# A change to a kernel

A Trainium2 kernel in raw Bass. Each change is traced through the code before it is run; then its result is given, and at the end why.

## The inputs

From the reference program:

~~~python
kernel_name = 'mk_decoder_postln_d1_seqx_r2_44c2c3'
~~~

The reference program's inputs, by name, type and shape:

~~~text
x: float32 [2, 1024, 512]
ctx_1024: float32 [2, 2048, 512]
L0_attn_Wq: float32 [512, 512]
L0_attn_bq: float32 [512]
L0_attn_Wk: float32 [512, 512]
L0_attn_bk: float32 [512]
L0_attn_Wv: float32 [512, 512]
L0_attn_bv: float32 [512]
L0_attn_Wo: float32 [512, 512]
L0_attn_bo: float32 [512]
L0_xattn_wq: float32 [512, 512]
L0_xattn_wk: float32 [512, 512]
L0_xattn_wv: float32 [512, 512]
L0_xattn_wo: float32 [512, 512]
L0_xattn_bo: float32 [512]
L0_ffn_router_w: float32 [512, 8]
L0_ffn_router_b: float32 [8]
L0_ffn_w1: float32 [8, 512, 1024]
L0_ffn_b1: float32 [8, 1024]
L0_ffn_w2: float32 [8, 1024, 512]
L0_ffn_b2: float32 [8, 512]
~~~

## The kernel

This version passes the check below. Parts that the changes do not touch are left out, as marked.

~~~python
import numpy as np
from contextlib import ExitStack
import concourse.bass as bass
from concourse import mybir
F32 = mybir.dt.float32
F32R = mybir.dt.float32r
I32 = mybir.dt.int32
U32 = mybir.dt.uint32
ALU = mybir.AluOpType
ACT = mybir.ActivationFunctionType
AX = mybir.AxisListType
P = 128
B, T, M, D = 2, 1024, 2048, 512
H, DH = 16, 32
HG = P // DH
NG = H // HG
NC = D // P
NT = T // P
NTOK = B * T
MT = M // P
HALF = 512
NH = T // HALF
E, F, TOPK = 8, 1024, 2
NF = F // P
CAP = -(-5 * NTOK * TOPK // (4 * E))
NS = CAP // P
SLOTS = E * CAP
TABLES = 4
SCALE = float(DH) ** -0.5
EPS = 1e-5
STK = 3 * DH
SHIFT = 2
RSQRT_MAGIC = 0x5F3759DF
class Engine:
    def __init__(self, handle, sem):
        self.handle, self.sem, self.count, self.queue, self.seen = handle, sem, 0, [], {}
    def wait(self, *tokens):
        for token in tokens:
            if token is None:
                continue
            sem, value = token
            if self.seen.get(id(sem), 0) < value:
                self.seen[id(sem)] = value
                self.queue.append((None, (sem, value), {}, None, 0))
    def quiet(self, fn, *args, **kw):
        self.queue.append((fn, args, kw, None, 0))
    def run(self, fn, *args, **kw):
        self.count += 1
        self.queue.append((fn, args, kw, self.sem, 1))
        return (self.sem, self.count)
    def then(self, fn, *args, **kw):
        if self.count:
            self.wait((self.sem, self.count))
        return self.run(fn, *args, **kw)
    def dma(self, stream, out, in_, **kw):
        stream.count += 16
        self.queue.append((self.handle.dma_start, (out, in_), kw, stream.sem, 16))
        return (stream.sem, stream.count)
    def indirect(self, stream, **kw):
        stream.count += 16
        self.queue.append((self.handle.indirect_dma_start, (), kw, stream.sem, 16))
        return (stream.sem, stream.count)
    def last(self):
        return (self.sem, self.count) if self.count else None
    def emit(self):
        for fn, args, kw, sem, by in self.queue:
            if fn is None:
                self.handle.wait_ge(*args)
            elif sem is None:
                fn(*args, **kw)
            else:
                fn(*args, **kw).then_inc(sem, by)
class Stream:
    def __init__(self, sem):
        self.sem, self.count = sem, 0
    def all(self):
        return (self.sem, self.count) if self.count else None
def program(nc, t):
    ctx = ExitStack()
    with ctx:
        def sem(name):
            return ctx.enter_context(nc.semaphore(name))
# ... lines 83 to 89 left out
        def stream(name):
            streams.append(Stream(sem(name)))
            return streams[-1]
        def streams_of(name, n):
            return [stream(f"{name}{i}") for i in range(n)]
        def sb(scope, name, shape, dt=F32):
            return scope.enter_context(nc.sbuf_tensor(name, shape, dt))
        V, S, G = nc.vector, nc.scalar, nc.gpsimd
        q_parts = nc.dram_tensor("q_parts", (B, H, 2, DH, T), F32).ap()
        k_parts = nc.dram_tensor("k_parts", (B, H, 2, DH, M), F32).ap()
        v_rows = nc.dram_tensor("v_rows", (B, NG, P, MT, P), F32).ap()
        one_row_parts = nc.dram_tensor("one_row_parts", (SHIFT, M), F32).ap()
        x1_rows = nc.dram_tensor("x1_rows", (NTOK, D), F32).ap()
        x2_rows = nc.dram_tensor("x2_rows", (NTOK + P, D), F32).ap()
        y_rows = nc.dram_tensor("y_rows", (NTOK + P, D), F32).ap()
        slot_tables = [nc.dram_tensor(f"slot_table{i}", (SLOTS + P, 2), F32).ap() for i in range(TABLES)]
        pairs = [ctx.enter_context(nc.psum_tensor(f"banks{2 * i}", [P, 2, HALF], F32)) for i in range(4)]
        bank_free = [None] * 8
        def bank(i):
            return pairs[i // 2][:, i % 2, :]
        def accumulate(out, operands, start=True, stop=True):
            for n, (lhsT, rhs) in enumerate(operands):
                first, last = start and n == 0, stop and n == len(operands) - 1
                issue = pe.run if n == len(operands) - 1 else pe.quiet
                done = issue(nc.tensor.matmul, out, lhsT, rhs, start=first, stop=last)
            return done
        identity = sb(ctx, "identity", [P, P])
        same_head = sb(ctx, "same_head", [P, P])
        head_of = sb(ctx, "head_of", [P, HG])
        earlier = sb(ctx, "earlier", [P, P])
        ones = sb(ctx, "ones", [P, P])
        expert_no = sb(ctx, "expert_no", [P, E])
        expert_base = sb(ctx, "expert_base", [P, E])
        router_bias = sb(ctx, "router_bias", [P, E])
        router_w = sb(ctx, "router_w", [P, NC, E])
        token_no = sb(ctx, "token_no", [P, B * NT])
        empty_row = sb(ctx, "empty_row", [P, 1])
        dump_slot = sb(ctx, "dump_slot", [P, 1])
        stats = sb(ctx, "stats", [P, 6])
        mean_var = sb(ctx, "mean_var", [P, NT, 2])
        rs_a, rs_b, rs_y = (sb(ctx, f"rsqrt_{n}", [P, NT]) for n in ("a", "b", "y"))
        const_in = stream("const_in")
        for tile, src in ((identity, t["identity"]), (same_head, t["same_head"]), (head_of, t["head_of"]),
                          (earlier, t["earlier"]), (ones, t["ones"]), (expert_no, t["expert_no"]),
                          (expert_base, t["expert_base"]), (token_no, t["token_no"]),
                          (dump_slot, t["dump_slot"]), (empty_row, t["empty_row"])):
            pool.dma(const_in, tile[:, :], src)
        pool.dma(const_in, router_bias[:, :], t["L0_ffn_router_b"].partition_broadcast(P))
        pool.dma(const_in, router_w[:, :, :], t["L0_ffn_router_w"].rearrange("(c p) e -> p c e", p=P))
        scratch_init = stream("scratch_init")
        for table in slot_tables:
            pool.dma(scratch_init, table, t["table_init"])
        pool.dma(scratch_init, x2_rows[NTOK:, :], t["zeros"])
        pool.dma(scratch_init, y_rows[NTOK:, :], t["zeros"])
        class Shelf:
            def __init__(self, at):
                self.at = at
            def __call__(self, name, shape, dt=F32):
                tensor = nc.alloc_sbuf_tensor_at(name, shape, dt, offset=self.at)
                size = 4 * int(np.prod(shape[1:]))
                self.at += -(-size // 32) * 32
                assert self.at <= nc.sbuf_top, name
                return tensor
        def rsqrt_of_variances(n):
            var, a, b, y = mean_var[:, 0:n, 1], rs_a[:, 0:n], rs_b[:, 0:n], rs_y[:, 0:n]
            dve.then(V.tensor_scalar, a, var, EPS, None, ALU.add)
            dve.then(V.tensor_scalar, y.bitcast(I32), a.bitcast(I32), 1, None, ALU.logical_shift_right)
            dve.then(V.tensor_scalar, y.bitcast(I32), y.bitcast(I32), -1.0, float(RSQRT_MAGIC), ALU.mult, ALU.add)
            dve.then(V.tensor_scalar, a, a, -0.5, None, ALU.mult)
            for _ in range(4):
                dve.then(V.tensor_tensor, b, y, y, ALU.mult)
                dve.then(V.tensor_tensor, b, b, a, ALU.mult)
                done = dve.then(V.scalar_tensor_tensor, y, b, 1.5, y, ALU.add, ALU.mult)
            return done
        def tile_statistics(row, n):
            dve.then(V.bn_stats, stats[:, :], row)
            return dve.then(V.bn_aggr, mean_var[:, n, :], stats[:, :])
        def normalise(out, row, n):
            return dve.run(V.tensor_scalar, out, row, mean_var[:, n, 0:1], rs_y[:, n:n + 1],
                           ALU.subtract, ALU.mult)
        def join(*extra):
            ends = [x.last() for x in engines] + [s.all() for s in streams] + list(extra)
            for engine in engines:
                engine.wait(*ends)
        HT = NT // NH
        b1c = sb(ctx, "b1c", [P, E, NF])
        table = sb(ctx, "table", [P, TABLES, E * NS, 2])
        tok = sb(ctx, "tok", [P, E * NS], U32)
        max4 = sb(ctx, "max4", [P, NT, HG, M // HALF])
        neg_max = sb(ctx, "neg_max", [P, NT, HG])
        max_hi = sb(ctx, "max_hi", [P, NT, HG], F32R)
        max_parts = sb(ctx, "max_parts", [P, NT, SHIFT, HG])
        TAIL_BYTES = 53504
        tail_base = (nc.sbuf_top - TAIL_BYTES) // 32 * 32
        loop_base = -(-nc.sbuf_base // 32) * 32
        put = Shelf(loop_base)
        NP = 4
        k_stack, q_stack = [put("k_stack0", [P, HG, M], F32R)], [put("q_stack0", [P, HG, T], F32R)]
        v_grp = [put(f"v_grp{i}", [P, MT, P]) for i in range(2)]
        probs = [put(f"probs{i}", [P, HG, HALF]) for i in range(NP)]
        shift_rows = put("shift_rows", [SHIFT * HG, T], F32R)
        context_base = put.at
        q_stack.append(put("q_stack1", [P, HG, T], F32R))
        k_stack.append(put("k_stack1", [P, HG, M], F32R))
        assert put.at <= tail_base
        put = Shelf(tail_base)
# ... lines 196 to 208 left out
        before = put("before", [P, HT + 1, E])
        slot_i = put("slot_i", [P, B * NT, TOPK], U32)
        entry = put("entry", [P, B * NT, TOPK, 2])
        put = Shelf(context_base)
        w_parts = {"k": [put(f"wk_{p}", [P, NC, D], F32R) for p in ("hi", "lo")],
# ... lines 214 to 241 left out
        def split(hi, lo, src, *ready):
            act.wait(*ready)
            rounded = act.run(S.activation, hi, src, ACT.Copy)
            dve.wait(rounded, *ready)
            return dve.run(V.tensor_tensor, lo, src, hi.bitcast(F32), ALU.subtract)
        def three_passes(left, right):
            return [(a, b_) for c in range(NC) for a, b_ in ((left[0][:, c], right[0][:, c]),
                                                             (left[0][:, c], right[1][:, c]),
                                                             (left[1][:, c], right[0][:, c]))]
        def columns(parts, cols):
            return [part[:, :, cols] for part in parts]
        def transpose_tile(i, row):
            for c in range(NC):
                issue = pe.run if c == NC - 1 else pe.quiet
                done = issue(nc.tensor.transpose, bank(i)[:, c * P:(c + 1) * P], row[:, c * P:(c + 1) * P],
                             identity[:, :])
            return done
        class Ring:
            def __init__(self, *banks):
                self.banks, self.turn = banks, 0
            def __call__(self):
                i = self.banks[self.turn % len(self.banks)]
                self.turn += 1
                pe.wait(bank_free[i])
                return i
        def together(main, beside, beside_units, first, last):
            done = 0
            for i, _ in enumerate(main):
                while done < min(beside_units, beside_units * (i + 1 - first) // (last - first)):
                    next(beside, None)
                    done += 1
            for _ in beside:
                pass
        def snapshot():
            return [x.last() for x in engines] + [s.all() for s in streams]
# ... lines 277 to 281 left out
        MCH = M // HALF
# ... lines 283 to 285 left out
        def load_chunk(m):
            if m < len(chunks):
                sp.wait(raw_free[m % 2])
                raw_ready[m] = sp.dma(raw_in[m % 2], raw[m % 2][:, :, :], chunks[m].rearrange("(c p) n -> p c n", p=P))
        def split_chunk(m, c):
            if m < len(chunks):
                hi, lo = src_parts[m % 2]
                chunk_ready[m] = raw_free[m % 2] = split(hi[:, c, :], lo[:, c, :], raw[m % 2][:, c, :],
                                                         raw_ready[m], chunk_used.get(m - 2))
        w_raw["k"] = raw[1]
        w_loaded, w_ready, w_used = {}, {}, {}
        def load_weight(name, src, tile, *free):
            sp.wait(*free)
            w_loaded[name] = sp.dma(w_in[name], tile[:, :, :], t[src].rearrange("(c p) n -> p c n", p=P))
        def split_weight(name, source, c):
            hi, lo = w_parts[name]
            w_ready[name] = split(hi[:, c, :], lo[:, c, :], source[:, c, :], w_loaded[name], w_used.get(name))
        load_chunk(0)
        load_weight("k", "wk_t", w_raw["k"])
# ... lines 305 to 310 left out
        tile_set = dve.run(V.memset, max_hi[:, :, :].bitcast(F32), 1.0)
        assert P * NT * HG == SHIFT * M
        ones_set = dve.run(V.memset, v_half[:, :, :, P:P + 1], 1.0)
        for c in range(NC):
# ... lines 315 to 323 left out
        def fetch_x(b, h):
            if b < B:
                sp.wait(x1_out[h].all(), x_used.get(h))
                loaded = sp.dma(x_in[h], x_nat[h][:, :, :], t["x"][b][h * HALF:(h + 1) * HALF, :]
                                .rearrange("(n p) d -> p n d", p=P))
                pool.wait(loaded, bias_ready)
                for k in range(HT):
                    x_ready[b, h] = pool.run(G.tensor_tensor, x_nat[h][:, k, :], x_nat[h][:, k, :],
                                             bias_rows["o"][:, :], ALU.add)
        sp.wait(tile_set)
        sp.dma(ones_out, one_row_parts.rearrange("r (p n) -> (r p) n", n=NT * HG),
               max_hi[:, :, :].rearrange("p n j -> p (n j)").bitcast(F32))
        fetch_x(0, 0)
        fetch_x(0, 1)
        parts_turn = 0
        def store_parts(i, done, dest):
            nonlocal parts_turn
            s = parts_turn % 2
            parts_turn += 1
            hi, lo = out_parts[s]
            bank_free[i] = stored = split(hi[:, :], lo[:, :], bank(i), done, part_out[s].all())
            sp.wait(stored)
            for part, tile in enumerate((hi, lo)):
                sp.dma(part_out[s], dest[:, part], tile[:, :].bitcast(F32))
# ... lines 348 to 352 left out
        def linear_attention_sums(b):
            for h in range(NH):
# ... lines 355 to 358 left out
                for n in range(HT):
                    x_tile = columns(src, slice(n * P, (n + 1) * P))
                    pe.wait(w_ready["k"])
                    i = main_bank()
# ... lines 363 to 369 left out
                    if m == 0 and n == 0:
                        for c in range(NC):
                            split_weight("v", w_raw["v"], c)
                    yield
                    pe.wait(w_ready["v"])
                    i = main_bank()
# ... lines 376 to 386 left out
                    split_chunk(m + 1, n)
                    yield
                for g in range(NG):
                    s = g % 2
                    pe.wait(w_ready["q"])
                    i = main_bank()
                    done = chunk_used[m] = accumulate(
                        bank(i), three_passes(columns(w_parts["q"], slice(g * P, (g + 1) * P)), src))
                    dve.wait(done, low_free[s])
                    below = dve.run(V.tensor_scalar, low[s][:, :], bank(i), bq_col[:, g:g + 1], 0.0, ALU.add, ALU.min)
                    act.wait(below)
                    act.run(S.activation, low[s][:, :], low[s][:, :], ACT.Exp)
                    above = bank_free[i] = act.run(S.activation, pre[s][:, :], bank(i), ACT.Relu,
                                                   bias=bq_col[:, g:g + 1])
                    dve.wait(above, q_used.get(h), w_ready["q"])
                    queries_ready[b, h] = low_free[s] = dve.run(V.tensor_tensor, q_t[:, g, h * HALF:(h + 1) * HALF],
                                                            pre[s][:, :], low[s][:, :], ALU.add)
                    yield
                    if g == 0:
                        pe.wait(keys_ready, ones_set)
                        for gg in range(NG):
# ... lines 408 to 412 left out
                            if h == 0:
                                bank_free[i] = dve.run(V.tensor_copy, kv_part[:, gg, :], bank(i)[:, 0:P + 1])
                            else:
                                bank_free[i] = dve.run(V.tensor_tensor, kv_part[:, gg, :], bank(i)[:, 0:P + 1],
                                                       kv_part[:, gg, :], ALU.add)
                        if h == NH - 1:
                            dve.wait(bank_free[i], kv_used[0], const_in.all())
                            for gg in range(NG):
                                dve.run(V.tensor_tensor, kv[:, gg, 0:P], kv_part[:, gg, 0:P], same_head[:, :], ALU.mult)
                                kv_ready[b] = dve.run(V.tensor_scalar, kv[:, gg, P:P + HG], head_of[:, :],
                                                      kv_part[:, gg, P:P + 1], None, ALU.mult)
                        if m == B * NH - 1:
                            load_weight("k", "xwk_t", xw_raw["k"], keys_used[0])
                            load_weight("v", "xwv_t", xw_raw["v"], keys_used[0])
                        yield
                    elif m == B * NH - 1:
                        for c in range(NC):
# ... lines 430 to 432 left out
        SUM_UNITS = NH * (2 * HT + NG + 1)
        def attention_rows(b):
            att_ready, att_used, att_t_ready, att_t_used = {}, {}, {}, [None]
            x1_ready, x1_t_ready = {}, {}
            def heads_of_tile(n):
                pe.wait(kv_ready[b], queries_ready[b, n // HT])
                dve.wait(att_used.get(n - 2))
                for pair in range(NG // 2):
                    i = side_bank()
# ... lines 442 to 445 left out
                    both = bank(i)[:, 0:2 * (P + HG)].rearrange("p (k w) -> p k w", k=2)
                    hs = slice(pair * 2 * HG, (pair + 1) * 2 * HG)
                    dve.wait(done)
                    dve.run(V.tensor_scalar, den[:, hs].rearrange("p (k h) -> p k h", k=2),
# ... lines 450 to 459 left out
            def transpose_heads(n):
                pe.wait(att_ready[n], const_in.all())
                i = side_bank()
                done = att_used[n] = transpose_tile(i, att[n % 2])
                act.wait(done, att_t_used[0])
                att_t_ready[n] = bank_free[i] = act.run(
                    S.activation, att_t[:, :, :].rearrange("p g n -> p (g n)"), bank(i), ACT.Copy)
            def project(n):
                rows = x_nat[n // HT][:, n % HT, :]
                pe.wait(att_t_ready[n], w_loaded["o"])
                i = side_bank()
                done = att_t_used[0] = accumulate(bank(i), [(att_t[:, g, :], wo[:, g, :]) for g in range(NG)])
                dve.wait(done, x_ready[b, n // HT])
                bank_free[i] = dve.run(V.tensor_tensor, rows, bank(i), rows, ALU.add)
                tile_statistics(rows, n % HT)
            def stage(n):
                if 2 <= n:
                    project(n - 2)
                if 1 <= n <= NT:
                    transpose_heads(n - 1)
                if n < NT:
                    heads_of_tile(n)
            def layernorm(h):
                dve.wait(rsqrt_of_variances(HT))
                for k in range(HT):
                    x1_ready[h] = normalise(x_nat[h][:, k, :], x_nat[h][:, k, :], k)
                sp.wait(x1_ready[h])
                first = b * T + h * HALF
                sp.dma(x1_out[h], x1_rows[first:first + HALF, :].rearrange("(n p) d -> p n d", p=P), x_nat[h][:, :, :])
            def transpose_x1(h, k):
                for k in (k, k + 1):
                    pe.wait(x1_ready[h])
                    i = side_bank()
                    done = x_used[h] = transpose_tile(i, x_nat[h][:, k, :])
                    act.wait(done, x1_t_used[0])
                    x1_t_ready[h] = bank_free[i] = act.run(S.activation, x1_t[:, :, k * P:(k + 1) * P],
                                                           bank(i).rearrange("p (c n) -> p c n", c=NC), ACT.Copy)
            def queries(h, g):
                pe.wait(x1_t_ready[h], w_loaded["xq"])
                i = side_bank()
                done = x1_t_used[0] = accumulate(bank(i), [(wxq[:, c, g * P:(g + 1) * P], x1_t[:, c, :])
                                                           for c in range(NC)])
                store_parts(i, done, q_parts[b, g * HG:(g + 1) * HG, :, :, h * HALF:(h + 1) * HALF])
            for n in range(HT + 2):
                stage(n)
                yield
            layernorm(0)
            stage(HT + 2)
            yield
            transpose_x1(0, 0)
            stage(HT + 3)
            yield
            transpose_x1(0, 2)
            fetch_x(b + 1, 0)
            stage(HT + 4)
            yield
            queries(0, 0)
            stage(HT + 5)
            yield
            layernorm(1)
            for g in range(1, NG):
                queries(0, g)
                yield
            for k in (0, 2):
                transpose_x1(1, k)
                yield
            fetch_x(b + 1, 1)
            for g in range(NG):
                queries(1, g)
                yield
        x1_t_used = [None]
        ROW_UNITS = NT + 2 + NG - 1 + 2 + NG
        def context(b):
            for mc in range(MCH):
# ... lines 534 to 537 left out
                for u in range(NG):
                    i = main_bank()
                    done = accumulate(bank(i), three_passes(columns(w_parts["k"], slice(u * P, (u + 1) * P)), src))
                    store_parts(i, done, k_parts[b, u * HG:(u + 1) * HG, :, :, mc * HALF:(mc + 1) * HALF])
                    yield
                    s = u % 2
                    i = main_bank()
                    done = chunk_used[m] = accumulate(
                        bank(i), three_passes(columns(src, slice(u * P, (u + 1) * P)), w_parts["v"]))
                    act.wait(done, v_out[s].all(), low_free[s])
                    copied = bank_free[i] = act.run(S.activation, pre[s][:, :], bank(i), ACT.Copy)
# ... lines 549 to 551 left out
                    split_chunk(m + 1, u)
                    yield
        CONTEXT_UNITS = MCH * 2 * NG
        assert HT == NC == NG == HALF // P
        for _ in linear_attention_sums(0):
# ... lines 557 to 561 left out
        if True:
            groups = [(b, g) for b in range(B) for g in range(NG)]
            KCH = M // HALF
# ... lines 565 to 571 left out
            def load_k(n, c, free=None):
                if n >= len(groups) or c >= KCH:
                    return
                b, g = groups[n]
                src = k_parts[b, g * HG:(g + 1) * HG, :, :, c * HALF:(c + 1) * HALF]
                dst = k_stack[n % 2][:, :, c * HALF:(c + 1) * HALF].bitcast(F32)
                sp.wait(free)
                sp.dma(k_in[n % 2][c], dst[0:2 * DH], src.rearrange("j l r m -> (l r) j m"))
                k_ready[n, c] = sp.dma(k_in[n % 2][c], dst[2 * DH:STK], src[:, 0].rearrange("j r m -> r j m"))
            def load_q(n, h, free=None):
                if n >= len(groups):
                    return
                b, g = groups[n]
                src = q_parts[b, g * HG:(g + 1) * HG, :, :, h * HALF:(h + 1) * HALF]
                dst = q_stack[n % 2][:, :, h * HALF:(h + 1) * HALF].bitcast(F32)
                sp.wait(free)
                sp.dma(q_in[n % 2][h], dst[0:DH], src[:, 0].rearrange("j r m -> r j m"))
                q_ready[n, h] = sp.dma(q_in[n % 2][h], dst[DH:STK], src.rearrange("j l r m -> (l r) j m"))
            def load_v(n, free=None):
                if n >= len(groups):
                    return
                b, g = groups[n]
                sp.wait(free)
                v_ready[n] = sp.dma(v_in[n % 2], v_grp[n % 2][:, :, :], v_rows[b, g])
            NUM, DEN = 6, 7
            next_score_bank, next_s_bank = Ring(0, 1, 2), Ring(3, 4, 5)
            def max_pass(n, ring):
                ks, qs = k_stack[n % 2], q_stack[n % 2]
                for mc in range(KCH):
                    pe.wait(k_ready[n, mc])
                    for nt in range(NT):
                        pe.wait(q_ready[n, nt * P // HALF])
                        for j in range(HG):
# ... lines 605 to 608 left out
                            bank_free[i] = dve.run(V.reduce_max, max4[:, nt, j, mc:mc + 1], bank(i), AX.X)
                            yield
            shift_taken = [None]
            PREPARE_UNITS = KCH * NT * HG + 2
            def prepare(n, ring):
                yield from max_pass(n, ring)
                dve.wait(shift_taken[0])
                dve.then(V.tensor_reduce, neg_max[:, :, :], max4[:, :, :, :], AX.X, ALU.max)
                dve.then(V.tensor_scalar, neg_max[:, :, :], neg_max[:, :, :], -1.0, None, ALU.mult)
                dve.then(V.tensor_copy, max_hi[:, :, :], neg_max[:, :, :])
                dve.then(V.tensor_copy, max_parts[:, :, 0, :], max_hi[:, :, :].bitcast(F32))
                parts_ready = dve.then(V.tensor_tensor, max_parts[:, :, 1, :], neg_max[:, :, :],
                                       max_hi[:, :, :].bitcast(F32), ALU.subtract)
                yield
                yield
                pe.wait(parts_ready)
                for h in range(NH):
                    i = ring()
                    for q in range(HALF // P):
                        nt = h * (HALF // P) + q
                        done = accumulate(bank(i)[0:SHIFT * HG, q * P:(q + 1) * P],
                                          [(max_parts[:, nt, :, :].rearrange("p l j -> p (l j)"), identity[:, :])])
                    act.wait(done, shift_in[(n - 1) % 2].all())
                    rows = bank_free[i] = act.run(S.activation, shift_rows[:, h * HALF:(h + 1) * HALF],
                                                  bank(i)[0:SHIFT * HG, :], ACT.Copy)
                shift_taken[0] = done
                sp.wait(rows, q_free[n % 2])
                for part in range(SHIFT):
                    shift_ready[n] = sp.dma(shift_in[n % 2], q_stack[n % 2][STK + part:STK + part + 1, :, :].bitcast(F32),
                                            shift_rows[part * HG:(part + 1) * HG, :].bitcast(F32))
# ... lines 639 to 643 left out
            def one_rows(n):
                for j in range(HG):
                    ones_ready[n] = sp.dma(ones_in, k_stack[n][STK:STK + SHIFT, j, :].bitcast(F32), one_row_parts)
            def first_group():
                load_q(0, 0)
                load_k(0, 0)
                for i, _ in enumerate(prepare(0, side_bank)):
                    if i == 0:
                        load_q(0, 1)
                        one_rows(0)
                    if i % (NT * HG) == NT:
                        load_k(0, 1 + i // (NT * HG))
                    yield
                load_v(0)
            sp.wait(*attention_end)
# ... lines 659 to 663 left out
            def fetch_rows(b, hh):
                ys = y_nat[hh]
                sp.wait(x2_out[hh].all(), rows_used.get(hh))
                y_ready = sp.dma(y_in[hh], ys[:, :, :], x1_rows[(b * NT + hh * HT) * P:(b * NT + (hh + 1) * HT) * P, :]
                                 .rearrange("(n p) d -> p n d", p=P))
                pool.wait(y_ready, xwo_ready)
                for k in range(HT):
                    rows_ready[b, hh] = pool.run(G.tensor_tensor, ys[:, k, :], ys[:, k, :], xbo_row[:, :], ALU.add)
            def project_rows(b, hh, chunks):
                ys = y_nat[hh]
                for k in range(HT):
# ... lines 675 to 682 left out
                    if NG - 1 in chunks:
                        tile_statistics(ys[:, k, :], k)
                    yield
            def rows_of(b, hh):
                ys = y_nat[hh]
                yield from project_rows(b, hh, [NG - 1])
                dve.wait(rsqrt_of_variances(HT))
                x2_ready = [normalise(ys[:, k, :], ys[:, k, :], k) for k in range(HT)]
                sp.wait(x2_ready[-1])
                first = (b * NT + hh * HT) * P
                for rows in (x2_rows, y_rows):
                    sp.dma(x2_out[hh], rows[first:first + HT * P, :].rearrange("(n p) d -> p n d", p=P), ys[:, :, :])
                yield
                x2_t_ready, x2_t_free = [None] * HT, [None] * HT
                def transpose_rows(k):
                    pe.wait(x2_ready[k])
                    i = next_s_bank()
                    for c in range(NC):
                        issue = pe.run if c == NC - 1 else pe.quiet
                        done = issue(nc.tensor.transpose, bank(i)[:, c * P:(c + 1) * P],
                                     ys[:, k, c * P:(c + 1) * P], identity[:, :])
                    rows_used[hh] = done
                    act.wait(done, x2_t_free[k - 2] if k >= 2 else None)
                    x2_t_ready[k] = bank_free[i] = act.run(
                        S.activation, x2_t[k % 2][:, :, :].rearrange("p c n -> p (c n)"), bank(i), ACT.Copy)
                def logits(k):
                    pe.wait(x2_t_ready[k])
                    i = next_s_bank()
                    x2_t_free[k] = done = accumulate(bank(i)[:, 0:E], [(x2_t[k % 2][:, c, :], router_w[:, c, :])
                                                                      for c in range(NC)])
                    dve.wait(done)
                    bank_free[i] = dve.run(V.tensor_tensor, lg[:, k, :], bank(i)[:, 0:E], router_bias[:, :], ALU.add)
                transpose_rows(0)
                transpose_rows(1)
                yield
                for k in range(HT):
                    logits(k)
                    if k + 2 < HT:
                        transpose_rows(k + 2)
                    yield
                def per_tile(x):
                    return x[:, :].unsqueeze(2).to_broadcast([P, HT, E])
                def per_expert(x):
                    return x[:, :].unsqueeze(1).to_broadcast([P, HT, E])
                def third(x, k):
                    return x[:, :, k:k + 1].to_broadcast([P, HT, E])
# ... lines 729 to 731 left out
                ex_ready = act.run(S.activation, ex8[:, :, :], lg[:, :, :], ACT.Exp)
                yield
                dve.wait(ex_ready)
                dve.then(V.reduce_sum, col["sum"][:, :], ex8[:, :, :], AX.X)
                dve.then(V.reciprocal, col["r"][:, :], col["sum"][:, :])
                dve.wait(dve.then(V.tensor_tensor, pr[:, :, :], ex8[:, :, :], per_tile(col["r"]), ALU.mult))
                for k in range(HT):
                    top_done = dve.run(V.max, top8[:, k, :], pr[:, k, :])
# ... lines 740 to 747 left out
                for k in range(HT):
                    before_ready = dve.then(V.tensor_tensor, before[:, k + 1, :], before[:, k, :], ms[:, k, :],
                                            ALU.add)
                yield
                pe.wait(before_ready)
                i = next_s_bank()
                for k in range(HT):
                    ranks_done = accumulate(bank(i)[:, k * E:(k + 1) * E],
                                            [(earlier[:, :], ms[:, k, :]), (ones[:, :], before[:, k, :])])
                rank = bank(i)[:, 0:HT * E].rearrange("p (n e) -> p n e", n=HT)
                dve.then(V.tensor_tensor, col["s"][:, :], top8[:, :, 0], top8[:, :, 1], ALU.add)
                dve.then(V.tensor_scalar, col["s"][:, :], col["s"][:, :], 1e-9, None, ALU.max)
                dve.then(V.reciprocal, col["r"][:, :], col["s"][:, :])
                dve.wait(ranks_done)
                dve.run(V.tensor_scalar, kp[:, :, :], rank, float(CAP), None, ALU.is_lt)
                bank_free[i] = dve.then(V.tensor_tensor, sv[:, :, :], rank, per_expert(expert_base), ALU.add)
                tiles = slice(b * NT + hh * HT, b * NT + (hh + 1) * HT)
                for k, oh in enumerate((oh0, oh1)):
                    dve.then(V.tensor_tensor, picked[:, :, :], oh[:, :, :], sv[:, :, :], ALU.mult)
                    dve.then(V.reduce_sum, col["slot"][:, :], picked[:, :, :], AX.X)
                    dve.then(V.tensor_tensor, picked[:, :, :], oh[:, :, :], kp[:, :, :], ALU.mult)
                    dve.then(V.reduce_sum, col["k"][:, :], picked[:, :, :], AX.X)
                    dve.then(V.tensor_scalar, col["slot"][:, :], col["slot"][:, :], dump_slot[:, :], None,
                             ALU.subtract)
                    dve.then(V.tensor_tensor, col["slot"][:, :], col["slot"][:, :], col["k"][:, :], ALU.mult)
                    dve.then(V.tensor_scalar, col["slot"][:, :], col["slot"][:, :], dump_slot[:, :], None, ALU.add)
                    dve.then(V.tensor_copy, slot_i[:, tiles, k], col["slot"][:, :])
                    dve.run(V.tensor_tensor, entry[:, tiles, k, 1], top8[:, :, k], col["r"][:, :], ALU.mult)
                    entry_ready = dve.run(V.tensor_copy, entry[:, tiles, k, 0], token_no[:, tiles])
                pool.wait(entry_ready, scratch_init.all())
                for n in range(tiles.start, tiles.stop):
                    for k in range(TOPK):
                        which = (n % 2) * TOPK + k
                        pool.wait(table_out[which].all())
                        pool.indirect(table_out[which], out=slot_tables[which],
                                      out_offset=bass.IndirectOffsetOnAxis(ap=slot_i[:, n, k:k + 1], axis=0),
                                      in_=entry[:, n, k, :], in_offset=None)
                yield
            sides = []
            def side():
                while sides:
                    try:
                        next(sides[0])
                        return
                    except StopIteration:
                        sides.pop(0)
            divisions = []
            PIECE = HALF // 8
            def divide(pieces):
                nonlocal divided
                for _ in range(min(pieces, len(divisions))):
                    copied, b, g, h, q = divisions.pop(0)
                    dve.wait(copied, heads_free.get((h, g)))
                    cols = slice(q * PIECE, (q + 1) * PIECE)
                    dve.run(V.reciprocal, den_c[:, cols], den_c[:, cols])
                    divided = heads_ready[h, g, q * PIECE // P] = dve.then(
                        V.tensor_tensor, heads_t[:, g, h * HALF + q * PIECE:h * HALF + (q + 1) * PIECE],
                        num_c[:, cols], den_c[:, cols], ALU.mult)
                    if q == HALF // PIECE - 1:
                        if g == NG - 2:
                            sides.append(project_rows(b, h, list(range(NG - 1))))
                        if g == NG - 1:
                            sides.append(rows_of(b, h))
            pending = []
            clock = 0
            def denominators(until):
                while pending and pending[0][0] <= until:
                    _, q, summed, mt, b, g, h = pending.pop(0)
                    pe.wait(summed)
                    if mt == 1:
                        pe.wait(bank_free[DEN])
                    for j in range(HG):
                        den_done = accumulate(bank(DEN)[j * DH:(j + 1) * DH, :],
                                              [(ones[:, 0:DH], probs[q][:, j, :])],
                                              start=mt == 1, stop=mt == MT - 1)
                    probs_free[q] = (den_done,)
                    if mt == MT - 1:
                        act.wait(den_done, divided)
                        bank_free[DEN] = copied = act.run(S.activation, den_c[:, :], bank(DEN), ACT.Copy)
                        divisions.extend((copied, b, g, h, q) for q in range(HALF // PIECE))
            divided = None
            for n, (b, g) in enumerate(groups):
                ks, qs, vs = k_stack[n % 2], q_stack[n % 2], v_grp[n % 2]
                ahead = prepare(n + 1, next_s_bank) if n + 1 < len(groups) else None
                todo = PREPARE_UNITS if ahead else 0
                steps = [(h, mt) for h in range(NH) for mt in range(MT)]
                FIRST, LAST = (0 if n else 4), 28
                issued = 0
                allowed = 0
                def maxima(count=1):
                    nonlocal issued, ahead
                    while ahead and count and issued < allowed:
                        next(ahead)
                        issued += 1
                        count -= 1
                    if ahead and issued == todo:
                        for _ in ahead:
                            pass
                        ahead = None
                def scores(h, mt, p, heads):
                    pe.wait(k_ready[n, mt * P // HALF], q_ready[n, h], shift_ready[n], ones_ready.get(n))
                    act.wait(*(probs_free[p] or ()))
                    for j in heads:
                        i = next_score_bank()
                        done = accumulate(bank(i), [(ks[0:STK + SHIFT, j, mt * P:(mt + 1) * P],
                                                     qs[0:STK + SHIFT, j, h * HALF:(h + 1) * HALF])])
                        act.wait(done)
                        exp_done = bank_free[i] = act.run(S.activation, probs[p][:, j, :], bank(i), ACT.Exp,
                                                          scale=SCALE)
                    maxima()
                    return p, exp_done, done
                def next_probs():
                    nonlocal probs_turn
                    probs_turn += 1
                    return (probs_turn - 1) % NP
                current = scores(*steps[0], next_probs(), range(HG))
                for s, (h, mt) in enumerate(steps):
                    p, exp_done, _ = current
                    denominators(clock)
                    maxima()
                    if ahead:
                        allowed = max(0, min(todo, -(-todo * (s + 1 - FIRST) // (LAST - FIRST))))
                    if n == 0 and s == 1:
                        for engine in (sp, act, dve, pool):
# ... lines 872 to 899 left out
                    if mt % 2 == 0:
                        even = p, num_done
                    else:
                        adder, handle = (dve, V) if n == len(groups) - 1 else (pool, G)
                        adder.wait(exp_done, even[1])
                        summed = adder.run(handle.tensor_tensor, probs[even[0]][:, :, :], probs[even[0]][:, :, :],
# ... lines 906 to 946 left out
        def fetch_w1(e):
            if e < E:
                sp.wait(raw_free.get(1))
                raw_ready[e, 1] = sp.dma(w1_in, w1_raw[:, :, :],
                                         t["L0_ffn_w1"][e].rearrange("(c p) f -> p c f", p=P))
        def fetch_w2(e):
            if e < E:
                sp.wait(raw_free.get(2))
                raw_ready[e, 2] = sp.dma(w2_in, w2_raw[:, :, :],
                                         t["L0_ffn_w2"][e].rearrange("(c p) d -> p c d", p=P))
        def split_w1(e, c, used):
            if e < E:
                dve.wait(used)
                split_ready[e, 1] = raw_free[1] = split(w1_hi[:, c, :], w1_lo[:, c, :], w1_raw[:, c, :],
                                                        used, raw_ready[e, 1])
        def split_w2(e, f, used):
            if e < E:
                dve.wait(used)
                split_ready[e, 2] = raw_free[2] = split(w2_hi[:, f:f + 2, :], w2_lo[:, f:f + 2, :],
                                                        w2_raw[:, f:f + 2, :], used, raw_ready[e, 2])
# ... lines 967 to 989 left out
        spare = table[:, 1, :, 0]
        dve.then(V.tensor_scalar, spare, number, 0.0, empty_row[:, :], ALU.is_equal, ALU.mult)
        dve.then(V.tensor_tensor, spare, spare, number, ALU.add)
        dve.then(V.tensor_scalar, spare, spare, -1.0, None, ALU.add)
# ... lines 994 to 997 left out
        def gather(e, i):
            if e < E:
                pool.wait(xg_free[i])
                xg_ready[e, i] = pool.indirect(
                    xg_in[i], out=xg[i][:, :], out_offset=None, in_=x2_rows,
                    in_offset=bass.IndirectOffsetOnAxis(ap=tok[:, e * NS + i:e * NS + i + 1], axis=0))
        next_t_bank, next_o_bank = Ring(4, 5), Ring(6, 7)
        xe_ready = {}
        def transposes(e, i, used):
# ... lines 1007 to 1010 left out
            for c in range(NC):
                issue = pe.run if c == NC - 1 else pe.quiet
                done = issue(nc.tensor.transpose, bank(k)[:, c * P:(c + 1) * P], xg[i][:, c * P:(c + 1) * P],
                             identity[:, :])
            xg_free[i] = done
            dve.wait(used)
            cols = slice(i * P, (i + 1) * P)
            xe_ready[e] = bank_free[k] = split(xe_hi[:, :, cols], xe_lo[:, :, cols],
                                               bank(k).rearrange("p (c n) -> p c n", c=NC), done, used)
        for i in range(NS):
# ... lines 1021 to 1031 left out
        HC = CAP // 2
        PARTS1 = ((w1_hi, xe_hi), (w1_hi, xe_lo), (w1_lo, xe_hi))
        PARTS2 = ((hid_hi, w2_hi), (hid_hi, w2_lo), (hid_lo, w2_hi))
        for e in range(E):
# ... lines 1036 to 1038 left out
            for f in range(NF):
# ... lines 1040 to 1042 left out
                for n, (w, x) in enumerate(terms):
                    for h in range(2):
                        last = n == len(terms) - 1
                        issue = pe.run if last and h else pe.quiet
                        done = issue(nc.tensor.matmul, pairs[pr_][:, h, 0:HC], w, x[:, h * HC:(h + 1) * HC],
                                     start=n == 0, stop=last)
                act.wait(done, hid_free[f % 2])
                hid_done = bank_free[2 * pr_] = bank_free[2 * pr_ + 1] = act.run(
                    S.activation, hid[f % 2][:, :].rearrange("p (h n) -> p h n", h=2), pairs[pr_][:, :, 0:HC],
                    ACT.Gelu, bias=b1c[:, e, f:f + 1])
                dve.wait(out_done_e)
                hid_ready = hid_free[f % 2] = split(hid_hi[:, f, :], hid_lo[:, f, :], hid[f % 2][:, :],
                                                    hid_done, out_done_e)
                if e and f < NF // 2:
                    split_w2(e, 2 * f, out_done_e)
            fetch_w2(e + 1)
            hidden_done = done
            pe.wait(split_ready[e, 2])
            for i in range(NS):
                transposes(e + 1, i, hidden_done)
                gather(e + 2, i)
                k = next_o_bank()
                if i == 0:
                    pe.wait(hid_ready)
                out_done_e = done = accumulate(bank(k), [(a[:, f, i * P:(i + 1) * P], w[:, f, :])
                                                         for f in range(NF) for a, w in PARTS2])
                s = eo_turn % 3
                eo_turn += 1
                dve.wait(done, b2_ready[e], eo_free[s])
                b2_free[e % 2] = bank_free[k] = dve.run(V.tensor_tensor, eo[s][:, :], bank(k), b2s[e % 2][:, :],
                                                        ALU.add)
                eo_ready = dve.then(V.tensor_scalar, eo[s][:, :], eo[s][:, :],
                                    weight[:, e * NS + i:e * NS + i + 1], None, ALU.mult)
                pool.wait(eo_ready, y_add.all())
                eo_free[s] = pool.indirect(
                    y_add, out=y_rows, in_=eo[s][:, :], in_offset=None, compute_op=ALU.add,
                    out_offset=bass.IndirectOffsetOnAxis(ap=tok[:, e * NS + i:e * NS + i + 1], axis=0))
                if i < NC:
                    split_w1(e + 1, i, hidden_done)
            fetch_w1(e + 2)
        added = y_add.all()
        join()
        with ExitStack() as scope:
            yf = Shelf(loop_base)("y_final", [P, B * NT, D])
            y_in2 = streams_of("yf_in", 4)
            Q4 = B * NT // 4
            for q in range(4):
                rows = y_rows[q * Q4 * P:(q + 1) * Q4 * P, :].rearrange("(n p) d -> p n d", p=P)
                sp.wait(added)
                sp.dma(y_in2[q], yf[:, q * Q4:(q + 1) * Q4, :], rows)
            out_flat = t["out"].rearrange("b s d -> (b s) d")
            for q in range(4):
                dve.wait(y_in2[q].all())
                for n in range(Q4):
                    dve.then(V.bn_stats, stats[:, :], yf[:, q * Q4 + n, :])
                    dve.then(V.bn_aggr, mean_var[:, n, :], stats[:, :])
                dve.wait(rsqrt_of_variances(Q4))
                for n in range(Q4):
                    done = normalise(yf[:, q * Q4 + n, :], yf[:, q * Q4 + n, :], n)
                act.wait(done)
                act.dma(out_done[q % 2], out_flat[q * Q4 * P:(q + 1) * Q4 * P, :].rearrange("(n p) d -> p n d", p=P),
                        yf[:, q * Q4:(q + 1) * Q4, :])
            act.wait(*[s.all() for s in streams])
        block = ctx.enter_context(nc.Block())
        @block.tensor
        def _(_eng):
            pe.emit()
        @block.vector
        def _(_eng):
            dve.emit()
        @block.scalar
        def _(_eng):
            act.emit()
        @block.gpsimd
        def _(_eng):
            pool.emit()
        @block.sync
        def _(_eng):
            sp.emit()
def kernel(**inputs):
    import concourse.bacc as _bacc
    from concourse.bass_utils import run_bass_kernel_spmd as _run
    arrays = {n: np.ascontiguousarray(inputs[n]) for n in (
        "x", "L0_attn_bk", "L0_attn_bv", "L0_attn_bo", "L0_xattn_bo", "L0_ffn_router_w",
        "L0_ffn_router_b", "L0_ffn_w1", "L0_ffn_w2", "L0_ffn_b2")}
    arrays["x_t"] = np.ascontiguousarray(np.transpose(inputs["x"], (0, 2, 1)))
    arrays["ctx_t"] = np.ascontiguousarray(np.transpose(inputs["ctx_1024"], (0, 2, 1)))
    arrays["bq_cols"] = np.ascontiguousarray(np.reshape(inputs["L0_attn_bq"], (NG, P)).transpose(1, 0))
    arrays["b1_cols"] = np.ascontiguousarray(np.reshape(inputs["L0_ffn_b1"], (E, NF, P)).transpose(2, 0, 1))
    for short, name in (("wq_t", "L0_attn_Wq"), ("wk_t", "L0_attn_Wk"), ("wv_t", "L0_attn_Wv"),
                        ("wo_t", "L0_attn_Wo"), ("xwq_t", "L0_xattn_wq"), ("xwk_t", "L0_xattn_wk"),
                        ("xwv_t", "L0_xattn_wv"), ("xwo_t", "L0_xattn_wo")):
        arrays[short] = np.ascontiguousarray(np.transpose(inputs[name], (1, 0)))
    lane, f32 = np.arange(P), np.float32
    arrays["identity"] = np.eye(P, dtype=f32)
# ... lines 1138 to 1142 left out
    arrays["expert_no"] = np.tile(np.arange(E, dtype=f32), (P, 1))
    arrays["expert_base"] = np.tile(np.arange(E, dtype=f32) * CAP, (P, 1))
    arrays["token_no"] = (np.arange(B * NT)[None, :] * P + lane[:, None] + 1).astype(f32)
    arrays["dump_slot"] = (SLOTS + lane[:, None]).astype(f32)
    arrays["empty_row"] = (NTOK + 1 + lane[:, None]).astype(f32)
# ... lines 1148 to 1150 left out
    for name, a in arrays.items():
        t[name] = nc.dram_tensor(f"in_{name}", a.shape, mybir.dt.from_np(a.dtype), kind="ExternalInput").ap()
        ins[f"in_{name}"] = a
    t["out"] = nc.dram_tensor("out_0", (B, T, D), F32, kind="ExternalOutput").ap()
# ... lines 1155 to 1158 left out
~~~

## The check

Each version is built for the chip and then run in the instruction-level simulator with its race detector on. The run must end, and the outputs must be finite and agree with the reference within bounds. A version can fail by a data race, a semaphore race, a deadlock, NaN or inf, wrong values, a read of memory that it has not written, or a refusal by the build. The simulator fills memory that was never written with NaN and refuses most reads of bytes that still belong to an earlier tile.

## Change 1, to the kernel above

~~~diff
--- before.py
+++ after.py
@@ -150,13 +150,14 @@
                 self.at += -(-size // 32) * 32
                 assert self.at <= nc.sbuf_top, name
                 return tensor
-        def rsqrt_of_variances(n):
-            var, a, b, y = mean_var[:, 0:n, 1], rs_a[:, 0:n], rs_b[:, 0:n], rs_y[:, 0:n]
+        def rsqrt_of_variances(n, first=0):
+            cols = slice(first, first + n)
+            var, a, b, y = mean_var[:, cols, 1], rs_a[:, cols], rs_b[:, cols], rs_y[:, cols]
             dve.then(V.tensor_scalar, a, var, EPS, None, ALU.add)
             dve.then(V.tensor_scalar, y.bitcast(I32), a.bitcast(I32), 1, None, ALU.logical_shift_right)
             dve.then(V.tensor_scalar, y.bitcast(I32), y.bitcast(I32), -1.0, float(RSQRT_MAGIC), ALU.mult, ALU.add)
             dve.then(V.tensor_scalar, a, a, -0.5, None, ALU.mult)
-            for _ in range(4):
+            for _ in range(3):
                 dve.then(V.tensor_tensor, b, y, y, ALU.mult)
                 dve.then(V.tensor_tensor, b, b, a, ALU.mult)
                 done = dve.then(V.scalar_tensor_tensor, y, b, 1.5, y, ALU.add, ALU.mult)
@@ -782,7 +783,7 @@
                         pool.indirect(table_out[which], out=slot_tables[which],
                                       out_offset=bass.IndirectOffsetOnAxis(ap=slot_i[:, n, k:k + 1], axis=0),
                                       in_=entry[:, n, k, :], in_offset=None)
-                yield
+                    yield
             sides = []
             def side():
                 while sides:
@@ -1084,6 +1085,7 @@
         join()
         with ExitStack() as scope:
             yf = Shelf(loop_base)("y_final", [P, B * NT, D])
+            stats4, neg_shift, normalised = sb(ctx, "stats4", [P, B * NT // 4, 6]), sb(ctx, "neg_shift", [P, NT]), {}
             y_in2 = streams_of("yf_in", 4)
             Q4 = B * NT // 4
             for q in range(4):
@@ -1093,12 +1095,23 @@
             out_flat = t["out"].rearrange("b s d -> (b s) d")
             for q in range(4):
                 dve.wait(y_in2[q].all())
+                first = q % 2 * Q4
+                dve.wait(normalised.get(q - 2))
                 for n in range(Q4):
-                    dve.then(V.bn_stats, stats[:, :], yf[:, q * Q4 + n, :])
-                    dve.then(V.bn_aggr, mean_var[:, n, :], stats[:, :])
-                dve.wait(rsqrt_of_variances(Q4))
+                    done = dve.run(V.bn_stats, stats4[:, n, :], yf[:, q * Q4 + n, :])
+                dve.wait(done)
                 for n in range(Q4):
-                    done = normalise(yf[:, q * Q4 + n, :], yf[:, q * Q4 + n, :], n)
+                    dve.run(V.bn_aggr, mean_var[:, first + n, :], stats4[:, n, :])
+                rs_ready = rsqrt_of_variances(Q4, first)
+                dve.wait(rs_ready)
+                cols = slice(first, first + Q4)
+                act.wait(dve.run(V.scalar_tensor_tensor, neg_shift[:, cols], mean_var[:, cols, 0], -1.0,
+                                 rs_y[:, cols], ALU.mult, ALU.mult))
+                for n in range(Q4):
+                    row = yf[:, q * Q4 + n, :]
+                    normalised[q] = done = act.run(S.activation, row, row, ACT.Identity,
+                                                   bias=neg_shift[:, first + n:first + n + 1],
+                                                   scale=rs_y[:, first + n:first + n + 1])
                 act.wait(done)
                 act.dma(out_done[q % 2], out_flat[q * Q4 * P:(q + 1) * Q4 * P, :].rearrange("(n p) d -> p n d", p=P),
                         yf[:, q * Q4:(q + 1) * Q4, :])
~~~

### Trace

1. The diff, hunk by hunk.
 a. `rsqrt_of_variances(n, first=0)` works on columns `first..first+n` of `mean_var`, `rs_a`, `rs_b`, `rs_y`, and Newton runs 3 times in place of 4.
 b. In `rows_of`, the `yield` after the table scatters moves inside `for n`, so 4 yields replace 1.
 c. `stats4` [P,4,6] and `neg_shift` [P,8] come from `sb(ctx, ...)` just after `yf = Shelf(loop_base)(...)`; `normalised` is a dict.
 d. The final layernorm writes one `stats4` row per tile, alternates column halves by `first = q % 2 * Q4`, and normalises on ScalarE with `bias=neg_shift`, `scale=rs_y`.

2. Are three Newton steps enough? The magic guess is off by about 3.4e-2. With error e going to about 1.5·e², the steps give 1.8e-3, 4.7e-6 and then about 3e-11, below fp32 rounding. The fp32 arithmetic on the integer pattern loses some 64 units of low mantissa, which is negligible beside 3.4e-2. The third step already reaches rounding, so values and routing hold.

3. Do the columns fit? `Q4` = 16/4 = 4, `first` is 0, 4, 0, 4, and `NT` = 8. Columns 4..8 lie inside [P, NT]. The older callers pass only `HT` = 4, with `first` = 0. In bounds.

4. Does the moved yield leave something unordered? Before the scatters stands `pool.wait(entry_ready, scratch_init.all())`. `entry_ready` is the last VectorE write of the block, and each scatter reads `slot_i[:, n, k:k+1]` and `entry[:, n, k, :]`, columns owned by this (b, hh). Work placed between yields cannot write them, since another `rows_of` has other `tiles`. No PSUM bank is held over the yield: `bank_free[i]` for the rank bank is set earlier. Pool's interleaved adds wait on ACT and PE, while `table_out[which].all()` waits on Pool's own earlier DMAs, so no cycle forms through these lines.

5. Is a later step starved by the extra yields? `side()` serves `sides[0]` until it stops, so order is kept; 3 more steps times 4 calls makes 12 more. The pacing and final drain lie in omitted lines, as does part of `project_rows`, so nothing is concluded from them. The printed lines show no fault here.

6. Waits in the final block, taking the new names as private bytes for the present. For q=0, `dve.wait(y_in2[0].all())`, then four `bn_stats` into separate `stats4` rows, then `dve.wait(done)` on the fourth, then four `bn_aggr`. The Trainium skill's VectorE page says a same-engine read after write is not safe without a semaphore; that wait supplies it. The first `dve.then` in the rsqrt waits for all `bn_aggr`. `dve.wait(rs_ready)` precedes the `neg_shift` product, and `act.wait(...)` on it covers `rs_y` as well.

7. Reuse across quarters: q=2 rewrites columns 0..4 after `dve.wait(normalised.get(0))`, the last of the four activations of q=0; q=3 does likewise for q=1. `stats4` of q=1 is rewritten after q=0's `bn_aggr`, which rsqrt waited for. The arithmetic is x·rs + (−mean·rs), right. Per-partition fp32 scale and bias are legal for an ACTIVATE. Under the private-bytes assumption this block closes.

8. Who owns the bytes of `stats4` and `neg_shift`? `sb` calls `nc.sbuf_tensor`, the ordinary allocator. Every printed `sb(ctx, ...)` before this, down to `max_parts`, stands above `loop_base = -(-nc.sbuf_base // 32) * 32`. So `loop_base` is the end of the ordinary allocations, rounded up. Everything after it is placed by `Shelf` through `alloc_sbuf_tensor_at(..., offset=self.at)`, with regions deliberately laid over one another (`Shelf(context_base)`, `Shelf(loop_base)` again for `y_final`). `y_final` takes 16·512·4 = 32768 bytes from `loop_base`.

9. Does placement by offset move the ordinary allocator? The printed code gives no line that reserves the `Shelf` region; the only limit consulted is `nc.sbuf_top`. With the base unmoved, `stats4` (4·6·4 = 96 bytes) starts at the base, that is at the front of `yf`: it covers `yf[:, 0, 0:24]`. `neg_shift` (32 bytes) follows, over `yf[:, 0, 24:32]`, up to alignment. If offset placement did raise the base instead, the new tensors would need room above a tail region set at `sbuf_top - 53504`; its fill is left out, so that branch cannot be formed.

10. Run the aliased bytes. q=0: `bn_stats` n=0 reads `yf[:, 0, :]` and writes into its first 24 bytes; n=1 writes bytes 24..48 of the same row, with `dve.run` and no wait between. Then `neg_shift` lands in that row. ACT n=0 rewrites all of `yf[:, 0, :]`, so it overwrites the biases that n=1..3 read, with no wait between those activations.

11. q=1 on VectorE waits only for `y_in2[1].all()` and `normalised.get(-1)`, which is None. Its `bn_stats` writes to `stats4` hit `yf[:, 0, 0:24]` while ACT of q=0 writes that row and the output DMA reads it. No token connects them. The Trainium skill's overview warns that engines run in parallel and unsynchronised access to the same memory is a hazard.

12. The values are wrong too: columns 0..32 of row 0 in every partition carry statistics, and the biases of later tiles are replaced. That would be found on comparison, after the race.

13. Weighing: steps 2 to 7 close as far as printed lines reach. The fault is the late `sb(ctx, ...)` laid under `y_final`, giving an unordered VectorE write against the ACT write and the output DMA read. A refusal for space, or a harmless placement, remains possible, since allocator behaviour is not printed. The forecast is a data race in the final layernorm.

Verdict before the run: it fails with a data race (chance of passing: 17 in 100).

### Result

The version read memory that it had not written, or went out of bounds.

~~~text
RuntimeError: Attempt to read data for sbuf tensor y_final_155 (id: 136) accessed memory that's potentially conflicting with
  - stats4 (line 96, 
~~~

## Trying a fix

Step 9 found it. `y_final_155` (id 136) is the refused read; `line 96` belongs to the cut `stats4` entry. A repair must supply private bytes: the shelf, continued after `yf`'s 32768 bytes, does so after `join()` without raising `loop_base`; `neg_shift` needs the same.

~~~diff
--- before.py
+++ after.py
@@ -1085,6 +1085,7 @@
         join()
         with ExitStack() as scope:
-            yf = Shelf(loop_base)("y_final", [P, B * NT, D])
-            stats4, neg_shift, normalised = sb(ctx, "stats4", [P, B * NT // 4, 6]), sb(ctx, "neg_shift", [P, NT]), {}
+            put = Shelf(loop_base)
+            yf = put("y_final", [P, B * NT, D])
+            stats4, neg_shift, normalised = put("stats4", [P, B * NT // 4, 6]), put("neg_shift", [P, NT]), {}
             y_in2 = streams_of("yf_in", 4)
             Q4 = B * NT // 4
~~~

The three tensors now occupy consecutive ranges of 32768, 96 and 32 bytes from `loop_base`, so no statistic or bias falls inside `yf`. The preceding `join()` orders earlier users of those bytes, and no earlier region moves. The waits between quarters then close as steps 6 and 7 found. The remaining risk is a late fault in the final activations or values, or routing work affected by the extra yields through left-out lines; neither weighs heavily. Chance of passing: 88 in 100.

The patched version passed the check.

The pass confirms that separate bytes for `stats4` and `neg_shift` remove the refused read; the patched version was not run on a chip. The patch cures the fault, adds no wait, and gives up no part of the change. The three Newton steps, the moved `yield` and the ScalarE normalisation passed only together, so none is proven alone. The printed code shows no other late `sb` call.

## Why change 1 failed

The deciding rule is the check's own: most reads of bytes that another tensor holds are refused, whether or not the accesses are ordered by waits. Before the change, `stats` and `mean_var` were allocated before `loop_base` was taken, and no printed `sb` call followed it. A chip would be harmed by the code as placed: `bn_stats` overwrites part of a row still to be normalised, and the activation of that row would overwrite `neg_shift` if it lies there too.

The trace in hindsight. Steps 8 to 11 reached the cause. Step 13 went wrong: "The forecast is a data race". It ranked the unordered VectorE write against the ACT accesses above the overlap itself, without asking which check acts first. In the q=0 pass of step 10 the ScalarE read of `yf[:, 0, :]` comes after the `stats4` writes into that row on every schedule, whatever q=1 does; the stated check refuses such a read.

The race of step 11 is real given the overlap: q=1 waits only for `y_in2[1].all()`, since `normalised.get(-1)` is None. The patched version lacks it, because the tensors no longer share bytes.

Step 12 overstates: "columns 0..32 of row 0 in every partition carry statistics". ACT rewrites the whole row in q=0, so what the output DMA reads is the result of normalising corrupted values, or later statistics from another quarter; what it reads depends on timing.

To carry over. When a change adds an ordinary `sb` allocation in a kernel that also places tensors by offset, check that it stands before the line that reads `nc.sbuf_base`, or that its bytes lie clear of every offset-placed tensor still in use; if the bytes overlap, expect the ownership check at a read of bytes that the other tensor holds, which needs no race.
